# Batch-0 start-up: first chunk of the second adjacency half loaded, split and gathered early, with the first batch's ScalarE and VectorE work reordered

A Trainium2 kernel in raw Bass, reviewed for correctness before it was run.

## The reference

~~~python
import numpy as np
import jax
import jax.numpy as jnp
def _softmax(x, axis=-1):
    return jax.nn.softmax(x, axis=axis)
def _gelu(x):
    return jax.nn.gelu(x, approximate=True)
def _silu(x):
    return jax.nn.silu(x)
def _sigmoid(x):
    return jax.nn.sigmoid(x)
def _layernorm(x, axis=-1, eps=1e-05):
    m = jnp.mean(x, axis=axis, keepdims=True)
    v = jnp.var(x, axis=axis, keepdims=True)
    return (x - m) / jnp.sqrt(v + eps)
def _scatter_add(tgt, idx, src, axis=0):
    return tgt.at[idx].add(src)
def _segment_sum(src, seg, n):
    return jax.ops.segment_sum(src, seg, n)
kernel_name = 'mk_adj_resnorm_d2_adj_r2_101dca'
def setup_inputs(seed: int=0):
    np.random.seed(seed)
    _w = jnp.asarray
    def _rec_inputs():
        import jax
        import jax.numpy as jnp
        _gk = jax.random.key(seed)
        x = -0.0003929 + 0.9999 * jax.random.normal(jax.random.fold_in(_gk, 1), (8, 1024, 256), jnp.float32)
        _a = jax.random.bernoulli(jax.random.fold_in(_gk, 2), 0.015625, (8, 1024, 1024))
        _a = jnp.logical_or(_a, jnp.swapaxes(_a, -1, -2))
        _a = jnp.logical_or(_a, jnp.eye(1024, dtype=bool))
        _af = _a.astype(jnp.float32)
        _af = _af * jax.random.uniform(jax.random.fold_in(_gk, 3), (8, 1024, 1024), jnp.float32, 0.05, 1)
        adj = _af
        return (x, adj)
    x, adj = _rec_inputs()
    def _L0_gnn_setup():
        import jax, jax.numpy as jnp
        import numpy as np
        EPS = 1e-06
        key = jax.random.key(seed)
        k1, k2, k3 = jax.random.split(key, 3)
        B, N, F, O = (8, 2048, 256, 256)
        x = jax.random.normal(k1, (B, N, F), dtype=jnp.float32)
        adj = jax.random.uniform(k2, (B, N, N), dtype=jnp.float32)
        W = jax.random.normal(k3, (O, 2 * F), dtype=jnp.float32) * (1.0 / np.sqrt(2 * F))
        return {'x': x, 'adj': adj, 'W': W}
    _L0_gnn_all = _L0_gnn_setup()
    _L0_gnn_in = {k: v for k, v in _L0_gnn_all.items() if k in ('W',)}
    del _L0_gnn_all
    def _L1_gnn_setup():
        import jax, jax.numpy as jnp
        import numpy as np
        N = 4096
        F = 256
        C = 256
        key = jax.random.key(seed)
        k1, k2, k3 = jax.random.split(key, 3)
        X = jax.random.normal(k1, (1, N, F), dtype=jnp.float32)
        A = jax.random.uniform(k2, (1, N, N), dtype=jnp.float32)
        kernel = jax.random.normal(k3, (F, C), dtype=jnp.float32) * (1.0 / np.sqrt(F))
        bias = jnp.zeros((C,), dtype=jnp.float32)
        return {'X': X, 'A': A, 'kernel': kernel, 'bias': bias}
    _L1_gnn_all = _L1_gnn_setup()
    _L1_gnn_in = {k: v for k, v in _L1_gnn_all.items() if k in ('kernel', 'bias')}
    del _L1_gnn_all
    return {'x': x, 'adj': adj, 'L0_gnn_W': _L0_gnn_in['W'], 'L1_gnn_kernel': _L1_gnn_in['kernel'], 'L1_gnn_bias': _L1_gnn_in['bias']}
def reference(x, adj, L0_gnn_W, L1_gnn_kernel, L1_gnn_bias):
    import jax
    import jax.numpy as jnp
    def _L0_gnn_ref(x, adj, W):
        import jax, jax.numpy as jnp
        import numpy as np
        EPS = 1e-06
        deg = jnp.sum(adj, axis=-1, keepdims=True)
        agg = jnp.einsum('bij,bjf->bif', adj, x) / jnp.maximum(deg, EPS)
        cat = jnp.concatenate([x, agg], axis=2)
        out = jnp.einsum('bnf,of->bno', cat, W)
        return jax.nn.relu(out)
    def _L1_gnn_ref(X, A, kernel, bias):
        import jax, jax.numpy as jnp
        import numpy as np
        N = 4096
        F = 256
        C = 256
        Ah = A + jnp.eye(A.shape[-1], dtype=A.dtype)[None, :, :]
        dh = jax.lax.rsqrt(jnp.sum(Ah, axis=-1))
        An = dh[:, :, None] * Ah * dh[:, None, :]
        out = jnp.einsum('bnm,bmf,fc->bnc', An, X, kernel) + bias
        return jax.nn.relu(out)
    x = _layernorm(x + _L0_gnn_ref(x, adj, L0_gnn_W), axis=-1)
    x = _layernorm(x + _L1_gnn_ref(x, adj, L1_gnn_kernel, L1_gnn_bias), axis=-1)
    return x
_drawn_inputs = setup_inputs
def setup_inputs(seed=0):
    import zlib
    import numpy as np
    out = dict(_drawn_inputs(seed))
    spreads = {'L1_gnn_bias': (0.0, 0.1)}
    factors = {}
    for name, (base, spread) in spreads.items():
        noise = np.random.default_rng([zlib.crc32(name.encode()), seed]).standard_normal(out[name].shape)
        drawn = base * np.exp(spread * noise) if base else spread * noise
        out[name] = jnp.asarray(drawn.astype(out[name].dtype))
    for name, factor in factors.items():
        out[name] = (out[name] * factor).astype(out[name].dtype)
    return out
~~~

## The kernel before

This version passed the check below.

Parts that the change does not touch are left out, as marked.

~~~python
import concourse.bass as bass
from concourse import mybir
from contextlib import ExitStack
F32 = mybir.dt.float32
F32R = mybir.dt.float32r
ALU = mybir.AluOpType
ACT = mybir.ActivationFunctionType
P = 128
B, N, F = 8, 1024, 256
T = N // P
FT = F // P
H = 2
NH = N // H
TH = T // H
CH = 4
JC = T // CH
NB = 4
NR = 4
XP = 2
WARM = 12
LINE = 128
HALF = LINE // 8
PART = (slice(0, NH // 2), slice(NH // 2, NH))
DEG_EPS = 1e-6
LN_EPS = 1e-5
def gnn_two_layers(nc, adjT, adjN, x, x_first, xT, xt_first, w, k, bias, out):
    ctx = ExitStack()
    with ctx:
        def sb(name, shape, dt=F32, align=32):
            return ctx.enter_context(nc.sbuf_tensor(name, shape, dt, align_bytes=align))
        def sem(name):
            return ctx.enter_context(nc.semaphore(name))
        raw = sb("adj_raw", [P, H, T, NH], F32, LINE)
        a_hi = sb("adj_hi", [P, H * T * NH], F32R, LINE)
        a_lo = sb("adj_lo", [P, H * T * NH], F32R, LINE)
        x_hi = sb("x_hi", [P, T, F], F32R, LINE)
        x_lo = sb("x_lo", [P, T, F], F32R, LINE)
        xt_hi = sb("xt_hi", [P, T, FT, P], F32R, LINE)
        xt_lo = sb("xt_lo", [P, T, FT, P], F32R, LINE)
# ... lines 40 to 45 left out
        x1 = sb("x1", [P, T, F])
        nat = sb("adj_nat", [P, NR, N])
        diag = sb("adj_diag", [P, T, P])
        pad = sb("pad", [P, HALF], F32, LINE)
        w_hi = sb("w_hi", [P, 2, FT, F], F32R)
        w_lo = sb("w_lo", [P, 2, FT, F], F32R)
        k_hi = sb("k_hi", [P, FT, F], F32R)
        k_lo = sb("k_lo", [P, FT, F], F32R)
        bias_sb = sb("bias_sb", [P, F])
        u1 = sb("u1", [P, 2, F])
# ... lines 56 to 77 left out
        w_raw = x1[:, 0:2 * FT, :].rearrange("p (o f) c -> p o f c", o=2)
        k_raw = u1
        ring_a = ctx.enter_context(nc.psum_tensor("ring_a", [P, NB, 512], F32))
        ring_b = ctx.enter_context(nc.psum_tensor("ring_b", [P, NB, 512], F32))
# ... lines 82 to 85 left out
        x_first_loaded = [sem(f"x_first_loaded{h}") for h in range(H)]
        raw_first_loaded = [sem(f"raw_first_loaded{i}") for i in range(CH)]
        x_loaded = [sem(f"x_loaded{h}") for h in range(H)]
        raw_loaded = [[sem(f"raw_loaded{h}{i}") for i in range(CH)] for h in range(H)]
        nat_loaded = [sem(f"nat_loaded{i}") for i in range(NR)]
        x1_free = [sem(f"x1_free{h}") for h in range(H)]
        warm_ready = sem("warm_ready")
        ident_zero, ident_done = sem("ident_zero"), sem("ident_done")
        w_hi_done, w_lo_done = sem("w_hi_done"), sem("w_lo_done")
        k_hi_done, k_lo_done = sem("k_hi_done"), sem("k_lo_done")
        x0_loaded = sem("x0_loaded")
        x0_hi_done, x0_lo_done = sem("x0_hi_done"), sem("x0_lo_done")
        adj0_left_hi, adj0_right_hi = sem("adj0_left_hi"), sem("adj0_right_hi")
        x_first_hi, x_first_lo = sem("x_first_hi"), sem("x_first_lo")
        adj_first_hi, adj_first_lo = sem("adj_first_hi"), sem("adj_first_lo")
        x_hi_done, x_lo_done = sem("x_hi_done"), sem("x_lo_done")
        xt_hi_done, xt_lo_done = sem("xt_hi_done"), sem("xt_lo_done")
        xt_first_loaded = sem("xt_first_loaded")
        xt_first_hi, xt_first_lo = sem("xt_first_hi"), sem("xt_first_lo")
        early_clamped, early_rdeg = sem("early_clamped"), sem("early_rdeg")
        adj_hi_done, adj_lo_done = sem("adj_hi_done"), sem("adj_lo_done")
        diag_ready = sem("diag_ready")
        diag_hi_done, diag_lo_done = sem("diag_hi_done"), sem("diag_lo_done")
        deg_done, deg_read = sem("deg_done"), sem("deg_read")
        deg_clamped, rdeg_done = sem("deg_clamped"), sem("rdeg_done")
        agg_done, agg_hi_done, agg_lo_done = sem("agg_done"), sem("agg_hi_done"), sem("agg_lo_done")
        proj0_done, proj0_scaled, proj0_read = sem("proj0_done"), sem("proj0_scaled"), sem("proj0_read")
        resid0_done = sem("resid0_done")
# ... lines 114 to 135 left out
        block = ctx.enter_context(nc.Block())
        def xt_pieces(t, first, end):
            return t[:, first * T // XP:end * T // XP, :, :].rearrange("p t f c -> p (t f c)")
        def xt_pair(t, i):
            return t[:, i * JC:(i + 1) * JC, :, :].rearrange("p t f c -> p (t f c)")
        def xt_source(n, first, end):
            return xT[n, first:end].rearrange("q p m -> p q m")
        def xt_target(first, end):
            return xt_pieces(xt_raw, first, end).rearrange("p (q m) -> p q m", q=end - first)
        def x_half(t, h):
            return t[:, h * TH:(h + 1) * TH, :]
        def adj_block(t, h, j, i0, n):
            at = (h * T + j) * NH + i0
            return t[:, at:at + n]
# ... lines 150 to 165 left out
        def last_g1(f, i):
            return ring_b[:, FT + f, 0:NH // 2] if i == 0 else ring_a[:, 2 + f, 0:NH // 2]
        def proj1_bank(t):
            return ring_a[:, t % NB, 0:F]
        def last_proj1_bank(t):
            return ring_a[:, t % NB, 0:F] if t % NB < 2 else ring_b[:, t % NB - 2, 0:F]
        @block.sync
        def _(sp):
            def load_adj(n, h, chunks=range(CH)):
                for i in chunks:
                    sp.dma_start(raw[:, h, i * JC:(i + 1) * JC, :],
                                 adjT[n, h, i * JC:(i + 1) * JC].rearrange("j p m -> p j m")
                                 ).then_inc(raw_loaded[h][i], 16)
            def load_x(n, h):
                pairs = CH // H
                sp.dma_start(x_half(x_sb, h).rearrange("p (i t) c -> p i (t c)", i=pairs),
                             x[n, pairs * h:pairs * (h + 1)].rearrange("i p m -> p i m")
                             ).then_inc(x_loaded[h], 16)
            def load_rows(n, t):
                i = t % NR
                sp.dma_start(nat[:, i, :], adjN[n, :, t, :]).then_inc(nat_loaded[i], 16)
            def store(b, h):
                sp.wait_ge(out_done, b * H + h + 1)
                sp.dma_start(x_half(out[b], h), x_half(x1, h)).then_inc(x1_free[h], 16)
            sp.dma_start(x_sb[:, 0, :], x_first[0]).then_inc(x0_loaded, 16)
            sp.dma_start(raw[:, 0, 0, :], adjT[0, 0, 0]).then_inc(raw_first_loaded[0], 16)
            sp.dma_start(x_sb[:, 1, :], x_first[1]).then_inc(x_first_loaded[0], 16)
            sp.dma_start(raw[:, 0, 1, :], adjT[0, 0, 1]).then_inc(raw_loaded[0][0], 16)
            for i in range(1, CH):
                loaded = x_first_loaded[i // 2] if i % 2 == 0 else x_loaded[i // 2]
                sp.dma_start(x_pair(x_sb, i).rearrange("p t c -> p (t c)"), x[0, i]).then_inc(loaded, 16)
                sp.dma_start(raw[:, 0, JC * i, :], adjT[0, 0, JC * i]).then_inc(raw_first_loaded[i], 16)
                sp.dma_start(raw[:, 0, JC * i + 1, :],
                             adjT[0, 0, JC * i + 1]).then_inc(raw_loaded[0][i], 16)
            sp.dma_start(w_raw[:, 0], w[0]).then_inc(w_loaded[0], 16)
            sp.dma_start(xt_pair(xt_raw, 0), xt_first[0]).then_inc(xt_first_loaded, 16)
            sp.dma_start(xt_pair(xt_raw, 1), xt_first[1]).then_inc(xt0_loaded[0], 16)
            sp.dma_start(w_raw[:, 1], w[1]).then_inc(w_loaded[1], 16)
            load_rows(0, 0)
            load_adj(0, 1, [0])
            load_rows(0, 1)
            load_adj(0, 1, [1])
            for t in range(2, NR):
                load_rows(0, t)
            load_adj(0, 1, range(2, CH))
            sp.dma_start(xt_target(1, XP), xt_source(0, 1, XP)).then_inc(xt0_loaded[1], 16)
            sp.dma_start(k_raw[:], k).then_inc(k_loaded, 16)
            sp.dma_start(bias_sb[:], bias).then_inc(bias_loaded, 16)
            for t in range(NR, T):
                sp.wait_ge(deg_done, t - NR + 1)
                load_rows(0, t)
            def batch(b, more, first=False):
                if first:
                    sp.wait_ge(xt_lo_done, XP)
                    sp.dma_start(xt_target(0, XP), xt_source(1, 0, XP)).then_inc(xt_loaded, 16)
                    sp.wait_ge(resid0_done, TH // 2)
                    load_x(1, 0)
                    for h in range(H):
                        sp.wait_ge(diag_ready, h + 1)
                        load_adj(1, h)
                    sp.wait_ge(resid0_done, T // 2)
                    load_x(1, 1)
                else:
                    for h in range(H):
                        sp.wait_ge(diag_ready, b * H + h + 1)
                        load_adj(b + 1, h)
                    store(b - 1, 1)
                    for h in range(H):
                        sp.wait_ge(resid0_done, b * (T // 2) + TH // 2 * (h + 1))
                        load_x(b + 1, h)
                for t in range(NR):
                    sp.wait_ge(deg_done, b * T + NR + t + 1)
                    load_rows(b + 1, t)
                if more:
                    sp.wait_ge(xt_lo_done, b * XP + 2 * XP)
                    sp.dma_start(xt_target(0, XP), xt_source(b + 2, 0, XP)).then_inc(xt_loaded, 16)
                store(b, 0)
                for t in range(NR, T):
                    sp.wait_ge(deg_done, b * T + T + t - NR + 1)
                    load_rows(b + 1, t)
            batch(0, True, True)
# ... lines 247 to 268 left out
        def _(act):
            def copy(o, i):
                return nc.scalar.activation(o, i, ACT.Copy)
            def split_adj(n, h, i):
                act.wait_ge(raw_loaded[h][i], 16 * (n + 1))
                copy(adj_chunk(a_hi, h, i), raw_chunk(h, i)).then_inc(adj_hi_done, 1)
            def split_x(n, h):
                act.wait_ge(x_loaded[h], 16 * (n + 1))
                copy(x_half(x_hi, h), x_half(x_sb, h)).then_inc(x_hi_done, 1)
            def split_xt(i):
                copy(xt_pieces(xt_hi, i, i + 1), xt_pieces(xt_raw, i, i + 1)).then_inc(xt_hi_done, 1)
            def degree(n, t):
                act.wait_ge(nat_loaded[t % NR], 16 * (n * (T // NR) + t // NR + 1))
                nc.scalar.activation(nat[:, t % NR, :], nat[:, t % NR, :], ACT.Copy,
                                     accum_out=deg[:, t:t + 1]).then_inc(deg_done, 1)
            def read_agg(b, n):
                act.wait_ge(agg_done, b * 4 + n + 1)
                copy(gath(gath_hi, n), ring_b[:, n, :]).then_inc(agg_hi_done, 1)
            def read_g(b, n):
                act.wait_ge(g_done, b * 4 + n + 1)
                copy(gath(gath_hi, n), ring_b[:, n, :]).then_inc(g_hi_done, 1)
            def read_last_g1(b, n, f, i):
                act.wait_ge(g_done, b * 4 + n + 1)
                copy(gath(gath_hi, FT + f)[:, PART[i]], last_g1(f, i)).then_inc(g_hi_done, 1)
            def root(b, step, m):
                act.wait_ge(var_ready, b * 4 + step + 1)
# ... lines 295 to 320 left out
            def norm1(b, h, tiles=range(TH), final=True):
                act.wait_ge(nb_done, b * 4 + H + h + 1)
                for q in tiles:
                    t = h * TH + q
                    last = nc.scalar.activation(x1[:, t, :], x1[:, t, :], ACT.Identity,
                                                scale=rstd1[:, q:q + 1], bias=nb[:, q:q + 1])
                if final:
                    last.then_inc(out_done, 1)
            def diagonal(b, h):
                act.wait_ge(agg_done, b * 4 + FT * (h + 1))
                act.wait_ge(diag_ready, b * H + h + 1)
                copy(adj_diagonal(a_hi, h), diag[:, h * TH:(h + 1) * TH, :]).then_inc(diag_hi_done, 1)
            def split_next(b, halves):
                act.wait_ge(xt_loaded, 16 * (b + 1))
                act.wait_ge(proj0_done, b * T + T)
                for i in range(XP):
                    split_xt(i)
                act.wait_ge(agg_done, b * 4 + 4)
                for h in halves:
                    split_x(b + 1, h)
            def batch(b, more, first=False):
                if first:
                    act.wait_ge(xt0_loaded[1], 16)
                    split_xt(1)
                    diagonal(0, 0)
                    act.wait_ge(k_loaded, 16)
                    copy(k_hi[:], k_raw[:]).then_inc(k_hi_done, 1)
                    for t in range(NR, T - 2):
                        degree(b, t)
                    read_agg(b, 2)
                else:
                    scale_proj0(b, 0, [0])
                    degree(b, T - 2)
                    scale_proj0(b, 0, [1])
                    degree(b, T - 1)
                    scale_proj0(b, 0, [2, 3])
                    norm1(b - 1, 1)
                    read_agg(b, 2)
                root(b, 0, 2 * TH)
                read_agg(b, 3)
                if first:
                    for t in range(T - 2, T):
                        degree(b, t)
                norm0(b, 0)
                scale_proj0(b, 1)
                diagonal(b, 1)
                if first:
                    split_next(b, [0])
                root(b, 1, 2 * TH)
                norm0(b, 1)
                if not more:
                    finish(b)
                    return
                if first:
                    split_x(b + 1, 1)
                else:
                    split_next(b, range(H))
                read_g(b, 0)
                read_g(b, 1)
                split_adj(b + 1, 0, 0)
                split_adj(b + 1, 0, 1)
                read_g(b, 2)
                split_adj(b + 1, 0, 2)
                split_adj(b + 1, 0, 3)
                read_g(b, 3)
                split_adj(b + 1, 1, 0)
                root(b, 2, TH)
                for i in range(1, CH):
                    split_adj(b + 1, 1, i)
                norm1(b, 0)
                act.wait_ge(deg_read, b * H + H)
                for t in range(NR):
                    degree(b + 1, t)
                read_agg(b + 1, 0)
                read_agg(b + 1, 1)
                diagonal(b + 1, 0)
# ... lines 397 to 432 left out
                nc.scalar.activation(u_last[:, q, :], x1[:, TH + q, :], ACT.Copy, scale=-1.0 / (F * root_f),
                                     accum_out=shift16[:, q:q + 1]).then_inc(act_mean_done, 1)
                act.wait_ge(act_mean_done, q + 1)
                nc.scalar.activation(u_last[:, q, :], x1[:, TH + q, :], ACT.Square, scale=1.0 / root_f,
                                     bias=shift16[:, q:q + 1],
                                     accum_out=moments[:, q, 1:2]).then_inc(act_var_done, 1)
            nc.scalar.preload_act_table(ACT.Sqrt)
            act.wait_ge(raw_first_loaded[0], 16)
            copy(adj_block(a_hi, 0, 0, 0, NH // 2), raw[:, 0, 0, 0:NH // 2]).then_inc(adj0_left_hi, 1)
            act.wait_ge(x_first_loaded[0], 16)
            copy(x_hi[:, 1, :], x_sb[:, 1, :]).then_inc(x_first_hi, 1)
            act.wait_ge(raw_loaded[0][0], 16)
            copy(adj_block(a_hi, 0, 1, 0, NH), raw[:, 0, 1, :]).then_inc(adj_hi_done, 1)
            for i in range(1, CH):
                act.wait_ge(x_first_loaded[i // 2] if i % 2 == 0 else x_loaded[i // 2], 16)
                copy(x_pair(x_hi, i), x_pair(x_sb, i)).then_inc(x_first_hi if i % 2 == 0 else x_hi_done, 1)
                act.wait_ge(raw_first_loaded[i], 16)
                copy(adj_block(a_hi, 0, JC * i, 0, NH), raw[:, 0, JC * i, :]).then_inc(adj_first_hi, 1)
                act.wait_ge(raw_loaded[0][i], 16)
                copy(adj_block(a_hi, 0, JC * i + 1, 0, NH), raw[:, 0, JC * i + 1, :]).then_inc(adj_hi_done, 1)
            act.wait_ge(w_loaded[0], 16)
            copy(w_hi[:, 0], w_raw[:, 0]).then_inc(w_hi_done, 1)
            act.wait_ge(xt_first_loaded, 16)
            copy(xt_pair(xt_hi, 0), xt_pair(xt_raw, 0)).then_inc(xt_first_hi, 1)
            act.wait_ge(xt0_loaded[0], 16)
            copy(xt_pair(xt_hi, 1), xt_pair(xt_raw, 1)).then_inc(xt_hi_done, 1)
            act.wait_ge(w_loaded[1], 16)
            copy(w_hi[:, 1], w_raw[:, 1]).then_inc(w_hi_done, 1)
            degree(0, 0)
            for n in range(FT):
                read_agg(0, n)
            split_adj(0, 1, 0)
            degree(0, 1)
            act.wait_ge(early_rdeg, 1)
            scale_tiles(0, 0, [0, 1])
            split_adj(0, 1, 1)
            for t in range(2, NR):
                degree(0, t)
            split_adj(0, 1, 2)
            scale_proj0(0, 0, [2, 3])
            split_adj(0, 1, 3)
            batch(0, True, True)
            with act.Fori(1, B - 1) as b:
                batch(b, True)
            batch(B - 1, False)
        @block.vector
        def _(dve):
            def minus(o, a, hi):
                return nc.vector.tensor_tensor(o, a, hi.bitcast(F32), ALU.subtract)
            def split_adj(n, h, i):
                dve.wait_ge(adj_hi_done, n * H * CH + h * CH + i + 1)
                minus(adj_chunk(a_lo, h, i), raw_chunk(h, i), adj_chunk(a_hi, h, i)).then_inc(adj_lo_done, 1)
            def add_identity(h):
                flat = raw[:, :, :, :].rearrange("p h j m -> p (h j m)")
                nc.vector.tensor_tensor(diag[:, h * TH:(h + 1) * TH, :], adj_diagonal(flat, h),
                                        ident[:, :, :].to_broadcast([P, TH, P]),
                                        ALU.add).then_inc(diag_ready, 1)
            def split_x(n, h):
                dve.wait_ge(x_hi_done, n * H + h + 1)
                minus(x_half(x_lo, h), x_half(x_sb, h), x_half(x_hi, h)).then_inc(x_lo_done, 1)
            def split_xt(n, i):
                dve.wait_ge(xt_hi_done, n * XP + i + 1)
                minus(xt_pieces(xt_lo, i, i + 1), xt_pieces(xt_raw, i, i + 1),
                      xt_pieces(xt_hi, i, i + 1)).then_inc(xt_lo_done, 1)
            def read_agg(b, n):
                dve.wait_ge(agg_hi_done, b * 4 + n + 1)
                minus(gath(gath_lo, n), ring_b[:, n, :], gath(gath_hi, n)).then_inc(agg_lo_done, 1)
            def read_g(b, n):
                dve.wait_ge(g_hi_done, b * 4 + n + 1)
                minus(gath(gath_lo, n), ring_b[:, n, :], gath(gath_hi, n)).then_inc(g_lo_done, 1)
            def read_last_g1(b, n, f, i):
                dve.wait_ge(g_hi_done, b * 4 + n + 1)
                minus(gath(gath_lo, FT + f)[:, PART[i]], last_g1(f, i),
                      gath(gath_hi, FT + f)[:, PART[i]]).then_inc(g_lo_done, 1)
            def early_degrees():
# ... lines 508 to 526 left out
            def residual0(b, h, q):
# ... lines 528 to 535 left out
                if q == TH - 2:
                    last.then_inc(stats_done, 1)
            def add_layer0(b, h, pairs=range(0, TH, 2)):
                for q in pairs:
# ... lines 540 to 594 left out
            def stats_pair(b, h, q):
# ... lines 596 to 599 left out
                if q == TH - 2:
                    last.then_inc(stats_done, 1)
            def add_layer1(b, h, pairs=range(0, TH, 2)):
                for q in pairs:
# ... lines 604 to 632 left out
            def lower_x1s(b, h, tiles=range(TH)):
                for q in tiles:
                    t = h * TH + q
                    dve.wait_ge(x1s_hi_done, b * T + t + 1)
                    nc.vector.scalar_tensor_tensor(
                        x1s_lo[:, t, :], x1[:, t, :], dh[:, h, q:q + 1],
                        x1s_hi[:, t, :].bitcast(F32), ALU.mult, ALU.subtract).then_inc(x1s_lo_done, 1)
            def diagonal(b, h):
                dve.wait_ge(diag_hi_done, b * H + h + 1)
                minus(adj_diagonal(a_lo, h), diag[:, h * TH:(h + 1) * TH, :],
                      adj_diagonal(a_hi, h)).then_inc(diag_lo_done, 1)
            def batch(b, more, first=False):
                if first:
                    split_xt(0, 1)
                    add_layer0(b, 0, [2])
                    variances(b, 0, TH)
                    diagonal(0, 0)
                    read_agg(b, 2)
                    read_agg(b, 3)
                    inverse_roots(b, 0, 2 * TH, dh[:, 0, :], dh[:, 0, TH:2 * TH])
                    add_identity(1)
                    inverse_degrees(b, 1)
                    dve.wait_ge(k_hi_done, 1)
                    minus(k_lo[:], k_raw[:], k_hi[:]).then_inc(k_lo_done, 1)
                    lower_x1s(b, 0)
                else:
                    inverse_degrees(b, 0)
                    add_layer0(b, 0)
                    variances(b, 0, TH)
                    read_agg(b, 2)
                    inverse_roots(b, 0, 2 * TH, dh[:, 0, :], dh[:, 0, TH:2 * TH])
                    read_agg(b, 3)
                    lower_x1s(b, 0)
                    inverse_degrees(b, 1)
                add_layer0(b, 1)
                variances(b, 1, TH)
                inverse_roots(b, 1, 2 * TH, dh[:, 1, :], dh[:, 1, TH:2 * TH])
                if first:
                    split_xt(b + 1, 0)
                lower_x1s(b, 1)
                diagonal(b, 1)
                if first:
                    dve.wait_ge(bias_loaded, 16)
                if not more:
                    finish(b)
                    return
                if not first:
                    split_xt(b + 1, 0)
                split_xt(b + 1, 1)
                split_x(b + 1, 0)
                if not first:
                    split_x(b + 1, 1)
                read_g(b, 0)
                read_g(b, 1)
                if first:
                    split_x(b + 1, 1)
                split_adj(b + 1, 0, 0)
                split_adj(b + 1, 0, 1)
                read_g(b, 2)
                split_adj(b + 1, 0, 2)
                split_adj(b + 1, 0, 3)
                add_identity(0)
                if first:
                    add_layer1(b, 0, [0])
                    read_g(b, 3)
                    add_layer1(b, 0, [2])
                else:
                    add_layer1(b, 0)
                    read_g(b, 3)
                variances(b, 2, 0)
                split_adj(b + 1, 1, 0)
                inverse_roots(b, 2, TH, rstd1[:], rstd1[:])
                for i in range(1, CH):
# ... lines 706 to 714 left out
                inverse_roots(b, 3, TH, rstd1[:], rstd1[:])
                diagonal(b + 1, 0)
            def finish(b):
                read_g(b, 0)
# ... lines 719 to 735 left out
            dve.wait_ge(x0_loaded, 16)
            nc.vector.tensor_copy(x_hi[:, 0, :], x_sb[:, 0, :]).then_inc(x0_hi_done, 1)
            dve.wait_ge(x0_hi_done, 1)
            minus(x_lo[:, 0, :], x_sb[:, 0, :], x_hi[:, 0, :]).then_inc(x0_lo_done, 1)
            dve.wait_ge(raw_first_loaded[0], 16)
            nc.vector.tensor_copy(adj_block(a_hi, 0, 0, NH // 2, NH // 2),
                                  raw[:, 0, 0, NH // 2:NH]).then_inc(adj0_right_hi, 1)
            dve.wait_ge(adj0_left_hi, 1)
            dve.wait_ge(adj0_right_hi, 1)
            minus(adj_block(a_lo, 0, 0, 0, NH), raw[:, 0, 0, :],
                  adj_block(a_hi, 0, 0, 0, NH)).then_inc(adj_first_lo, 1)
            dve.wait_ge(x_first_hi, 1)
            minus(x_lo[:, 1, :], x_sb[:, 1, :], x_hi[:, 1, :]).then_inc(x_first_lo, 1)
            dve.wait_ge(adj_hi_done, 1)
            minus(adj_block(a_lo, 0, 1, 0, NH), raw[:, 0, 1, :],
                  adj_block(a_hi, 0, 1, 0, NH)).then_inc(adj_lo_done, 1)
            for i in range(1, CH):
                dve.wait_ge(x_first_hi if i % 2 == 0 else x_hi_done, i // 2 + 1)
                minus(x_pair(x_lo, i), x_pair(x_sb, i),
                      x_pair(x_hi, i)).then_inc(x_first_lo if i % 2 == 0 else x_lo_done, 1)
                dve.wait_ge(adj_first_hi, i)
                minus(adj_block(a_lo, 0, JC * i, 0, NH), raw[:, 0, JC * i, :],
                      adj_block(a_hi, 0, JC * i, 0, NH)).then_inc(adj_first_lo, 1)
                dve.wait_ge(adj_hi_done, i + 1)
                minus(adj_block(a_lo, 0, JC * i + 1, 0, NH), raw[:, 0, JC * i + 1, :],
                      adj_block(a_hi, 0, JC * i + 1, 0, NH)).then_inc(adj_lo_done, 1)
            dve.wait_ge(w_hi_done, 1)
            minus(w_lo[:, 0], w_raw[:, 0], w_hi[:, 0]).then_inc(w_lo_done, 1)
            dve.wait_ge(xt_first_hi, 1)
            minus(xt_pair(xt_lo, 0), xt_pair(xt_raw, 0), xt_pair(xt_hi, 0)).then_inc(xt_first_lo, 1)
            dve.wait_ge(xt_hi_done, 1)
            minus(xt_pair(xt_lo, 1), xt_pair(xt_raw, 1), xt_pair(xt_hi, 1)).then_inc(xt_lo_done, 1)
            dve.wait_ge(w_hi_done, 2)
            minus(w_lo[:, 1], w_raw[:, 1], w_hi[:, 1]).then_inc(w_lo_done, 1)
            for n in range(FT):
                read_agg(0, n)
            dve.wait_ge(ident_done, 1)
            add_identity(0)
            split_adj(0, 1, 0)
            early_degrees()
            sum_layer0(0, 0, 0)
            split_adj(0, 1, 1)
            residual0(0, 0, 0)
            inverse_degrees(0, 0, 2)
            for i in range(2, CH):
                split_adj(0, 1, i)
            batch(0, True, True)
            with dve.Fori(1, B - 1) as b:
                batch(b, True)
            batch(B - 1, False)
        @block.tensor
        def _(pe):
            def product(o, parts, first=True, final=True):
                for i, (lhi, llo, rhi, rlo) in enumerate(parts):
                    last_part = final and i == len(parts) - 1
                    nc.tensor.matmul(o, lhi, rhi, start=(first and i == 0), stop=False)
                    nc.tensor.matmul(o, lhi, rlo, start=False, stop=False)
                    last = nc.tensor.matmul(o, llo, rhi, start=False, stop=last_part)
                return last
            def spread(o, hi, lo, h, f, j, rows=slice(0, NH)):
                cols = slice(f * P, (f + 1) * P)
                i0, n = rows.start, rows.stop - rows.start
                return product(o, [(hi[:, j, cols], lo[:, j, cols], adj_block(a_hi, h, j, i0, n),
                                    adj_block(a_lo, h, j, i0, n))], j == 0, j == T - 1)
            def gather_first(b, sources):
                for j in sources:
                    if j % JC == 0:
                        pe.wait_ge(adj_lo_done, b * H * CH + j // JC + 1)
                    if j % TH == 0:
                        pe.wait_ge(x_lo_done, b * H + j // TH + 1)
                    for f in range(FT):
                        last = spread(ring_b[:, f, :], x_hi, x_lo, 0, f, j)
                        if j == T - 1:
                            last.then_inc(agg_done, 1)
            def gather_start():
                pe.wait_ge(warm_ready, 1)
                for _ in range(WARM):
                    nc.tensor.matmul(ring_a[:, 0, 0:F], x1s_hi[:, 0, 0:P], x1s_hi[:, 0, :],
                                     start=True, stop=True)
                for j in range(T):
                    i = j // JC
                    a_at, x_at = adj_block(a_hi, 0, j, 0, NH), x_hi[:, j, :]
                    if j == 0:
                        pe.wait_ge(x0_hi_done, 1)
                        pe.wait_ge(adj0_left_hi, 1)
                        pe.wait_ge(adj0_right_hi, 1)
                    elif j == 1:
                        pe.wait_ge(x_first_hi, 1)
                        pe.wait_ge(adj_hi_done, 1)
                    elif j % JC == 0:
                        pe.wait_ge(x_first_hi if j % TH == 0 else x_hi_done, j // TH + 1)
                        pe.wait_ge(adj_first_hi, i)
                    else:
                        pe.wait_ge(adj_hi_done, i + 1)
                    for f in range(FT):
                        nc.tensor.matmul(ring_b[:, f, :], x_at[:, f * P:(f + 1) * P], a_at,
                                         start=(j == 0), stop=False)
                    if j == 0:
                        pe.wait_ge(x0_lo_done, 1)
                    elif j == 1:
                        pe.wait_ge(x_first_lo, 1)
                    elif j % JC == 0:
                        pe.wait_ge(x_first_lo if j % TH == 0 else x_lo_done, j // TH + 1)
                    for f in range(FT):
                        nc.tensor.matmul(ring_b[:, f, :], x_lo[:, j, f * P:(f + 1) * P], a_at,
                                         start=False, stop=False)
                    pe.wait_ge(adj_first_lo if j % JC == 0 else adj_lo_done, i + 1)
                    for f in range(FT):
                        last = nc.tensor.matmul(ring_b[:, f, :], x_at[:, f * P:(f + 1) * P],
                                                adj_block(a_lo, 0, j, 0, NH), start=False, stop=(j == T - 1))
                        if j == T - 1:
                            last.then_inc(agg_done, 1)
            def gather_second(b, f):
                for j in range(T):
                    if f == 0 and j % JC == 0:
                        pe.wait_ge(adj_lo_done, b * H * CH + CH + j // JC + 1)
                    last = spread(ring_b[:, FT + f, :], x_hi, x_lo, 1, f, j)
                last.then_inc(agg_done, 1)
            def gather_second_both(b):
                for i in range(CH):
                    pe.wait_ge(adj_lo_done, b * H * CH + CH + i + 1)
                    for f in range(FT):
                        for j in range(i * JC, (i + 1) * JC):
                            last = spread(ring_b[:, FT + f, :], x_hi, x_lo, 1, f, j)
                        if i == CH - 1:
                            last.then_inc(agg_done, 1)
            def project_x(t):
                product(ring_a[:, t % NB, 0:F],
                        [(xt_hi[:, t, f, :], xt_lo[:, t, f, :], w_hi[:, 0, f, :], w_lo[:, 0, f, :])
# ... lines 865 to 870 left out
            def propagate(b, h, f, sources):
                for j in sources:
                    if h == 0 and f == 0:
                        pe.wait_ge(x1s_lo_done, b * T + j + 1)
                    last = spread(ring_b[:, FT * h + f, :], x1s_hi, x1s_lo, h, f, j)
                if sources[-1] == T - 1:
                    last.then_inc(g_done, 1)
            def propagate_last(f, i, sources):
                for j in sources:
                    last = spread(last_g1(f, i), x1s_hi, x1s_lo, 1, f, j, PART[i])
                if sources[-1] == T - 1:
                    last.then_inc(g_done, 1)
            def project1(t, bank=proj1_bank):
                cols = slice(t * P, (t + 1) * P)
                product(bank(t), [(gath_hi[:, f, cols], gath_lo[:, f, cols], k_hi[:, f, :], k_lo[:, f, :])
                                  for f in range(FT)]).then_inc(proj1_done, 1)
            def batch(b, more, first=False):
                if first:
                    pe.wait_ge(w_lo_done, 1)
# ... lines 890 to 927 left out
                propagate(b, 1, 0, range(TH, T))
                pe.wait_ge(k_lo_done, 1)
                pe.wait_ge(g_lo_done, b * 4 + 2)
                for t in range(TH):
# ... lines 932 to 968 left out
def kernel(x, adj, L0_gnn_W, L1_gnn_kernel, L1_gnn_bias):
# ... lines 970 to 987 left out
    ins = [nc.dram_tensor(name, a.shape, F32, kind="ExternalInput").ap() for name, a in arrays.items()]
    out = nc.dram_tensor("out", (B, P, T, F), F32, kind="ExternalOutput").ap()
# ... lines 990 to 993 left out
~~~

## The change

The first gather of batch 0 is starved by DMA, so the author loads blocks j=0 and j=1 of the second row half early. `gather_start` multiplies them into `ring_b` banks 2 and 3 while the `x` tiles for j=0,1 are already on chip. `gather_second_both` then covers only chunks 1 to 3. In the first batch the remaining splits, aggregate reads, degree sums, diagonal update and `k_lo` split move so that the engines stall less, and the PE warm-up grows to 14 matmuls.

~~~diff
--- before.py
+++ after.py
@@ -16,9 +16,9 @@
 JC = T // CH
 NB = 4
 NR = 4
 XP = 2
-WARM = 12
+WARM = 14
 LINE = 128
 HALF = LINE // 8
 PART = (slice(0, NH // 2), slice(NH // 2, NH))
 DEG_EPS = 1e-6
@@ -97,8 +97,10 @@
         x0_hi_done, x0_lo_done = sem("x0_hi_done"), sem("x0_lo_done")
         adj0_left_hi, adj0_right_hi = sem("adj0_left_hi"), sem("adj0_right_hi")
         x_first_hi, x_first_lo = sem("x_first_hi"), sem("x_first_lo")
         adj_first_hi, adj_first_lo = sem("adj_first_hi"), sem("adj_first_lo")
+        corner_loaded = sem("corner_loaded")
+        corner_hi, corner_lo = sem("corner_hi"), sem("corner_lo")
         x_hi_done, x_lo_done = sem("x_hi_done"), sem("x_lo_done")
         xt_hi_done, xt_lo_done = sem("xt_hi_done"), sem("xt_lo_done")
         xt_first_loaded = sem("xt_first_loaded")
         xt_first_hi, xt_first_lo = sem("xt_first_hi"), sem("xt_first_lo")
@@ -188,10 +190,12 @@
                 sp.wait_ge(out_done, b * H + h + 1)
                 sp.dma_start(x_half(out[b], h), x_half(x1, h)).then_inc(x1_free[h], 16)
             sp.dma_start(x_sb[:, 0, :], x_first[0]).then_inc(x0_loaded, 16)
             sp.dma_start(raw[:, 0, 0, :], adjT[0, 0, 0]).then_inc(raw_first_loaded[0], 16)
+            sp.dma_start(raw[:, 1, 0, :], adjT[0, 1, 0]).then_inc(corner_loaded, 16)
             sp.dma_start(x_sb[:, 1, :], x_first[1]).then_inc(x_first_loaded[0], 16)
-            sp.dma_start(raw[:, 0, 1, :], adjT[0, 0, 1]).then_inc(raw_loaded[0][0], 16)
+            for h in range(H):
+                sp.dma_start(raw[:, h, 1, :], adjT[0, h, 1]).then_inc(raw_loaded[h][0], 16)
             for i in range(1, CH):
                 loaded = x_first_loaded[i // 2] if i % 2 == 0 else x_loaded[i // 2]
                 sp.dma_start(x_pair(x_sb, i).rearrange("p t c -> p (t c)"), x[0, i]).then_inc(loaded, 16)
                 sp.dma_start(raw[:, 0, JC * i, :], adjT[0, 0, JC * i]).then_inc(raw_first_loaded[i], 16)
@@ -201,14 +205,14 @@
             sp.dma_start(xt_pair(xt_raw, 0), xt_first[0]).then_inc(xt_first_loaded, 16)
             sp.dma_start(xt_pair(xt_raw, 1), xt_first[1]).then_inc(xt0_loaded[0], 16)
             sp.dma_start(w_raw[:, 1], w[1]).then_inc(w_loaded[1], 16)
             load_rows(0, 0)
-            load_adj(0, 1, [0])
-            load_rows(0, 1)
             load_adj(0, 1, [1])
-            for t in range(2, NR):
+            for t in range(1, NR):
                 load_rows(0, t)
-            load_adj(0, 1, range(2, CH))
+                if t == 1:
+                    load_adj(0, 1, [2])
+            load_adj(0, 1, [3])
             sp.dma_start(xt_target(1, XP), xt_source(0, 1, XP)).then_inc(xt0_loaded[1], 16)
             sp.dma_start(k_raw[:], k).then_inc(k_loaded, 16)
             sp.dma_start(bias_sb[:], bias).then_inc(bias_loaded, 16)
             for t in range(NR, T):
@@ -344,11 +348,12 @@
                     split_xt(1)
                     diagonal(0, 0)
                     act.wait_ge(k_loaded, 16)
                     copy(k_hi[:], k_raw[:]).then_inc(k_hi_done, 1)
-                    for t in range(NR, T - 2):
-                        degree(b, t)
+                    degree(b, NR)
                     read_agg(b, 2)
+                    read_agg(b, 3)
+                    degree(b, NR + 1)
                 else:
                     scale_proj0(b, 0, [0])
                     degree(b, T - 2)
                     scale_proj0(b, 0, [1])
@@ -356,10 +361,11 @@
                     scale_proj0(b, 0, [2, 3])
                     norm1(b - 1, 1)
                     read_agg(b, 2)
                 root(b, 0, 2 * TH)
-                read_agg(b, 3)
-                if first:
+                if not first:
+                    read_agg(b, 3)
+                else:
                     for t in range(T - 2, T):
                         degree(b, t)
                 norm0(b, 0)
                 scale_proj0(b, 1)
@@ -438,12 +444,15 @@
                                      accum_out=moments[:, q, 1:2]).then_inc(act_var_done, 1)
             nc.scalar.preload_act_table(ACT.Sqrt)
             act.wait_ge(raw_first_loaded[0], 16)
             copy(adj_block(a_hi, 0, 0, 0, NH // 2), raw[:, 0, 0, 0:NH // 2]).then_inc(adj0_left_hi, 1)
+            act.wait_ge(corner_loaded, 16)
+            copy(adj_block(a_hi, 1, 0, 0, NH), raw[:, 1, 0, :]).then_inc(corner_hi, 1)
             act.wait_ge(x_first_loaded[0], 16)
             copy(x_hi[:, 1, :], x_sb[:, 1, :]).then_inc(x_first_hi, 1)
-            act.wait_ge(raw_loaded[0][0], 16)
-            copy(adj_block(a_hi, 0, 1, 0, NH), raw[:, 0, 1, :]).then_inc(adj_hi_done, 1)
+            for h in range(H):
+                act.wait_ge(raw_loaded[h][0], 16)
+                copy(adj_block(a_hi, h, 1, 0, NH), raw[:, h, 1, :]).then_inc(adj_hi_done, 1)
             for i in range(1, CH):
                 act.wait_ge(x_first_loaded[i // 2] if i % 2 == 0 else x_loaded[i // 2], 16)
                 copy(x_pair(x_hi, i), x_pair(x_sb, i)).then_inc(x_first_hi if i % 2 == 0 else x_hi_done, 1)
                 act.wait_ge(raw_first_loaded[i], 16)
@@ -460,18 +469,17 @@
             copy(w_hi[:, 1], w_raw[:, 1]).then_inc(w_hi_done, 1)
             degree(0, 0)
             for n in range(FT):
                 read_agg(0, n)
-            split_adj(0, 1, 0)
+            split_adj(0, 1, 1)
             degree(0, 1)
             act.wait_ge(early_rdeg, 1)
             scale_tiles(0, 0, [0, 1])
-            split_adj(0, 1, 1)
+            split_adj(0, 1, 2)
             for t in range(2, NR):
                 degree(0, t)
-            split_adj(0, 1, 2)
+            split_adj(0, 1, 3)
             scale_proj0(0, 0, [2, 3])
-            split_adj(0, 1, 3)
             batch(0, True, True)
             with act.Fori(1, B - 1) as b:
                 batch(b, True)
             batch(B - 1, False)
@@ -645,16 +653,14 @@
                 if first:
                     split_xt(0, 1)
                     add_layer0(b, 0, [2])
                     variances(b, 0, TH)
-                    diagonal(0, 0)
                     read_agg(b, 2)
                     read_agg(b, 3)
                     inverse_roots(b, 0, 2 * TH, dh[:, 0, :], dh[:, 0, TH:2 * TH])
+                    diagonal(0, 0)
                     add_identity(1)
                     inverse_degrees(b, 1)
-                    dve.wait_ge(k_hi_done, 1)
-                    minus(k_lo[:], k_raw[:], k_hi[:]).then_inc(k_lo_done, 1)
                     lower_x1s(b, 0)
                 else:
                     inverse_degrees(b, 0)
                     add_layer0(b, 0)
@@ -666,8 +672,11 @@
                     inverse_degrees(b, 1)
                 add_layer0(b, 1)
                 variances(b, 1, TH)
                 inverse_roots(b, 1, 2 * TH, dh[:, 1, :], dh[:, 1, TH:2 * TH])
+                if first:
+                    dve.wait_ge(k_hi_done, 1)
+                    minus(k_lo[:], k_raw[:], k_hi[:]).then_inc(k_lo_done, 1)
                 if first:
                     split_xt(b + 1, 0)
                 lower_x1s(b, 1)
                 diagonal(b, 1)
@@ -743,21 +752,25 @@
             dve.wait_ge(adj0_left_hi, 1)
             dve.wait_ge(adj0_right_hi, 1)
             minus(adj_block(a_lo, 0, 0, 0, NH), raw[:, 0, 0, :],
                   adj_block(a_hi, 0, 0, 0, NH)).then_inc(adj_first_lo, 1)
+            dve.wait_ge(corner_hi, 1)
+            minus(adj_block(a_lo, 1, 0, 0, NH), raw[:, 1, 0, :],
+                  adj_block(a_hi, 1, 0, 0, NH)).then_inc(corner_lo, 1)
             dve.wait_ge(x_first_hi, 1)
             minus(x_lo[:, 1, :], x_sb[:, 1, :], x_hi[:, 1, :]).then_inc(x_first_lo, 1)
-            dve.wait_ge(adj_hi_done, 1)
-            minus(adj_block(a_lo, 0, 1, 0, NH), raw[:, 0, 1, :],
-                  adj_block(a_hi, 0, 1, 0, NH)).then_inc(adj_lo_done, 1)
+            for h in range(H):
+                dve.wait_ge(adj_hi_done, h + 1)
+                minus(adj_block(a_lo, h, 1, 0, NH), raw[:, h, 1, :],
+                      adj_block(a_hi, h, 1, 0, NH)).then_inc(adj_lo_done, 1)
             for i in range(1, CH):
                 dve.wait_ge(x_first_hi if i % 2 == 0 else x_hi_done, i // 2 + 1)
                 minus(x_pair(x_lo, i), x_pair(x_sb, i),
                       x_pair(x_hi, i)).then_inc(x_first_lo if i % 2 == 0 else x_lo_done, 1)
                 dve.wait_ge(adj_first_hi, i)
                 minus(adj_block(a_lo, 0, JC * i, 0, NH), raw[:, 0, JC * i, :],
                       adj_block(a_hi, 0, JC * i, 0, NH)).then_inc(adj_first_lo, 1)
-                dve.wait_ge(adj_hi_done, i + 1)
+                dve.wait_ge(adj_hi_done, H + i)
                 minus(adj_block(a_lo, 0, JC * i + 1, 0, NH), raw[:, 0, JC * i + 1, :],
                       adj_block(a_hi, 0, JC * i + 1, 0, NH)).then_inc(adj_lo_done, 1)
             dve.wait_ge(w_hi_done, 1)
             minus(w_lo[:, 0], w_raw[:, 0], w_hi[:, 0]).then_inc(w_lo_done, 1)
@@ -768,18 +781,17 @@
             dve.wait_ge(w_hi_done, 2)
             minus(w_lo[:, 1], w_raw[:, 1], w_hi[:, 1]).then_inc(w_lo_done, 1)
             for n in range(FT):
                 read_agg(0, n)
+            split_adj(0, 1, 1)
             dve.wait_ge(ident_done, 1)
             add_identity(0)
-            split_adj(0, 1, 0)
             early_degrees()
             sum_layer0(0, 0, 0)
-            split_adj(0, 1, 1)
+            split_adj(0, 1, 2)
             residual0(0, 0, 0)
             inverse_degrees(0, 0, 2)
-            for i in range(2, CH):
-                split_adj(0, 1, i)
+            split_adj(0, 1, 3)
             batch(0, True, True)
             with dve.Fori(1, B - 1) as b:
                 batch(b, True)
             batch(B - 1, False)
@@ -813,47 +825,58 @@
                     nc.tensor.matmul(ring_a[:, 0, 0:F], x1s_hi[:, 0, 0:P], x1s_hi[:, 0, :],
                                      start=True, stop=True)
                 for j in range(T):
                     i = j // JC
-                    a_at, x_at = adj_block(a_hi, 0, j, 0, NH), x_hi[:, j, :]
-                    if j == 0:
-                        pe.wait_ge(x0_hi_done, 1)
-                        pe.wait_ge(adj0_left_hi, 1)
-                        pe.wait_ge(adj0_right_hi, 1)
-                    elif j == 1:
-                        pe.wait_ge(x_first_hi, 1)
-                        pe.wait_ge(adj_hi_done, 1)
-                    elif j % JC == 0:
-                        pe.wait_ge(x_first_hi if j % TH == 0 else x_hi_done, j // TH + 1)
-                        pe.wait_ge(adj_first_hi, i)
-                    else:
-                        pe.wait_ge(adj_hi_done, i + 1)
-                    for f in range(FT):
-                        nc.tensor.matmul(ring_b[:, f, :], x_at[:, f * P:(f + 1) * P], a_at,
-                                         start=(j == 0), stop=False)
-                    if j == 0:
-                        pe.wait_ge(x0_lo_done, 1)
-                    elif j == 1:
-                        pe.wait_ge(x_first_lo, 1)
-                    elif j % JC == 0:
-                        pe.wait_ge(x_first_lo if j % TH == 0 else x_lo_done, j // TH + 1)
-                    for f in range(FT):
-                        nc.tensor.matmul(ring_b[:, f, :], x_lo[:, j, f * P:(f + 1) * P], a_at,
-                                         start=False, stop=False)
-                    pe.wait_ge(adj_first_lo if j % JC == 0 else adj_lo_done, i + 1)
-                    for f in range(FT):
-                        last = nc.tensor.matmul(ring_b[:, f, :], x_at[:, f * P:(f + 1) * P],
-                                                adj_block(a_lo, 0, j, 0, NH), start=False, stop=(j == T - 1))
-                        if j == T - 1:
-                            last.then_inc(agg_done, 1)
+                    x_at = x_hi[:, j, :]
+                    for h in range(H if i == 0 else 1):
+                        a_at, rows = adj_block(a_hi, h, j, 0, NH), ring_b[:, FT * h:FT * h + FT, :]
+                        if j == 0 and h == 0:
+                            pe.wait_ge(x0_hi_done, 1)
+                            pe.wait_ge(adj0_left_hi, 1)
+                            pe.wait_ge(adj0_right_hi, 1)
+                        elif j == 0:
+                            pe.wait_ge(corner_hi, 1)
+                        elif j == 1:
+                            pe.wait_ge(x_first_hi, 1)
+                            pe.wait_ge(adj_hi_done, h + 1)
+                        elif j % JC == 0:
+                            pe.wait_ge(x_first_hi if j % TH == 0 else x_hi_done, j // TH + 1)
+                            pe.wait_ge(adj_first_hi, i)
+                        else:
+                            pe.wait_ge(adj_hi_done, H + i)
+                        for f in range(FT):
+                            nc.tensor.matmul(rows[:, f, :], x_at[:, f * P:(f + 1) * P], a_at,
+                                             start=(j == 0), stop=False)
+                        if j == 0:
+                            pe.wait_ge(x0_lo_done, 1)
+                        elif j == 1:
+                            pe.wait_ge(x_first_lo, 1)
+                        elif j % JC == 0:
+                            pe.wait_ge(x_first_lo if j % TH == 0 else x_lo_done, j // TH + 1)
+                        for f in range(FT):
+                            nc.tensor.matmul(rows[:, f, :], x_lo[:, j, f * P:(f + 1) * P], a_at,
+                                             start=False, stop=False)
+                        if j == 0 and h == 1:
+                            pe.wait_ge(corner_lo, 1)
+                        elif j == 1:
+                            pe.wait_ge(adj_lo_done, h + 1)
+                        elif j % JC == 0:
+                            pe.wait_ge(adj_first_lo, i + 1)
+                        else:
+                            pe.wait_ge(adj_lo_done, H + i)
+                        for f in range(FT):
+                            last = nc.tensor.matmul(rows[:, f, :], x_at[:, f * P:(f + 1) * P],
+                                                    adj_block(a_lo, h, j, 0, NH), start=False, stop=(j == T - 1))
+                            if j == T - 1:
+                                last.then_inc(agg_done, 1)
             def gather_second(b, f):
                 for j in range(T):
                     if f == 0 and j % JC == 0:
                         pe.wait_ge(adj_lo_done, b * H * CH + CH + j // JC + 1)
                     last = spread(ring_b[:, FT + f, :], x_hi, x_lo, 1, f, j)
                 last.then_inc(agg_done, 1)
             def gather_second_both(b):
-                for i in range(CH):
+                for i in range(1, CH):
                     pe.wait_ge(adj_lo_done, b * H * CH + CH + i + 1)
                     for f in range(FT):
                         for j in range(i * JC, (i + 1) * JC):
                             last = spread(ring_b[:, FT + f, :], x_hi, x_lo, 1, f, j)
~~~

## The check

The check is the build for the chip, then a run in the instruction-level simulator with its race detector on. The run must end, and the outputs must be finite and agree with the reference within bounds. The ways it can end:

A. it passes
B. a data race: two accesses to the same memory (SBUF, PSUM or DRAM) that nothing orders, a PSUM bank conflict among them
C. a semaphore race: a wait that different increments can meet, or an increment or clear that is not ordered with a wait and can change what the wait sees
D. deadlock or hang: instructions wait on each other for ever, whether the build finds the cycle, the simulator stops, or the run times out
E. NaN or inf turns up in an output or on the way
F. wrong values: finite, but they differ from the reference by more than the check allows
G. a read of memory that was never written or still holds another tile's data, or an access out of bounds
H. the build refuses the kernel: no space, an operand or instruction that the hardware rules do not allow, or a check of the builder such as low-precision accumulation
I. the chip stops the program with an error

## The review, before the run

Highest risk: the shared counters whose order of increments changed.

**`adj_hi_done`.** ScalarE now counts (h0,j1)=1, (h1,j1)=2, then i=1..3 gives 3, 4, 5. `split_adj(0,1,1..3)` gives 6, 7, 8. The total for batch 0 is still 8 = H*CH, so the formula for later batches holds. VectorE waits `h + 1`, then `H + i` = 3, 4, 5. Inside `split_adj` it waits 4+i+1 = 6, 7, 8. Each matches its producer.

**`adj_lo_done`.** VectorE uses the same order and the same values. PE waits `h + 1` at j=1, `H + i` at odd j≥3, and 6, 7, 8 in `gather_second_both`. All match.

**`adj_first_lo`.** j=0 gives 1 and i=1..3 give 2..4. PE waits `i + 1`. For j=0, h=0 the branch falls through to `j % JC == 0` and waits 1, which is right.

**`corner_loaded`, `corner_hi`, `corner_lo`.** Each has one increment. PE waits `corner_hi` before a_hi(1,0) and `corner_lo` before a_lo(1,0).

**`raw_loaded[1][0]`.** The j=1 block brings it to 16, and `load_adj(1, 1)` brings it to 32, which `split_adj(1,1,0)` expects. That reload waits `diag_ready` 2. By then VectorE has passed read_agg 2 and 3, which depend on PE having consumed the corner, so raw(1,0..1) has no reader left. SP still loads each half-1 chunk exactly once: j=0 and j=1 separately, then [1], [2], [3].

**PSUM.** Banks 2 and 3 of `ring_b` get `start=(j == 0)` once per f. They stay open through `gather_start`, since stop is set only at j=T-1, and are continued by `spread` with j≥2, hence without start. The other shown writers up to then (warm-up, `project_x`) use `ring_a`. By the Trainium skill page "PSUM — Partial Sum Buffer", start clears written-bits for its own bank only, so banks 0 and 1 are not disturbed. ScalarE and VectorE read banks 0 and 1 meanwhile. `agg_done` gets two increments in `gather_start`, because at j=7 the h loop is `range(1)`, and two in `gather_second_both`. The total is 4.

**Start-up cycles.** ScalarE runs left half, corner, x1, two j=1 blocks, then i. VectorE waits for these in the same order. SP issues all the loads involved without a wait. VectorE's earlier `split_adj(0,1,1)` needs ScalarE's split, which follows read_agg 0 and 1; VectorE reads those as well. Split 2 still follows `scale_tiles` on ScalarE and `sum_layer0` on VectorE. Split 3 on ScalarE now precedes `scale_proj0(0,0,[2,3])` and no longer depends on its waits; the scaling now stands behind split 3's load, which SP issues without a wait.

**First batch.** ScalarE takes read_agg 3 before `root`. In `gather_second_both` the only waits are `adj_lo_done`, and the last precedes both f=0 and f=1 of the final chunk, so `agg_done` 4 follows 3 without help from ScalarE. `root` needs `variances`, which VectorE issues before read_agg 2. Degrees remain in the order 4, 5, 6, 7, so the `deg_done` thresholds and `nat` slots hold.

**`diagonal(0, 0)` on VectorE** now follows `inverse_roots`. It still waits `diag_hi_done`, which ScalarE raises after `agg_done` 2, so PE has finished its old a_lo reads. It precedes `lower_x1s(b, 0)`, which propagation needs anyway.

**Least trusted: the late `k_lo`.** `k_raw = u1`, so a layer-0 write to `u1` would now spoil it. However, `sum_layer0(0, 0, 0)`, `residual0(0, 0, 0)` and `add_layer0(b, 0, [2])` already ran before the old `k_lo`, with the k DMA unordered against the first two. Writes to `u1` there would have raced or given wrong values in the version that passed. Layer-1 use needs `project1`, which follows `pe.wait_ge(k_lo_done, 1)`. VectorE raises `k_lo_done` before `lower_x1s(b, 1)`, so PE cannot be stuck on it. Some layer-0 bodies and PE's first-batch call order are not shown, which leaves a residue of doubt.

**Also safe.** `rows[:, f, :]` is ordinary slicing of a slice. Shapes and dtypes equal those already used. Three more semaphores stay, by the visible count, within the 256 on the core, of which some are reserved. The h=1 diagonal lies in j=4..7, away from the corner. The sums keep their terms; only their timing and the order of some additions change.

A 88, B 4, C 1, D 3, E 0.5, F 2, G 0.5, H 1, I 0.
Forecast: A.

## The result

The version passed the check. It also gave the right result on a Trainium2 chip.

## Which parts matter

Each of these was run through the same check:

- the change without its part at lines 192 to 351 (from `sp.dma_start(x_sb[:, 1, :], x_first[1]).then_inc(x_first_loaded[0], 16`) of the kernel before: deadlocked ("DeadlockException: Deadlock detected! / simulate(): machine quiescent with 43 timeline(s) still parked — deadlock: /   core 0 I-1659: parked on DeviceAcquire { device: Engine { engine: PE, component: WAIT_STAGE }, role: OTHER, parts: DeviceParts { mask: 65535, mode: 0 } }")
- the change without its part at lines 670 to 759 (from `if first:`) of the kernel before: failed with a data race ("RaceCondition: Single-core race (core 0) / READ(adj_raw) without proper synchronization with prior op WRITE(adj_raw) that updates raw_loaded01 to 16, but this READ only waited on raw_loaded01 >= 0. The prior op is SDMA packets on HWDGE queue of SP (qSPDynamicHW) engines 0,1,2,3,4,5,6,7,8,9,10,11,12,13,14,15 (#8 on engine 0). / Prior Instruction I-60 :  SP DMACopy out=[dt.float32@adj_raw_set+1536:[[8192, 128], [1, 512]]] in=[dt.float32@adjT_set+196608:[[512, 128], [1, 512]]] queue=qSPDynamicHW mode=Copy oob_is_err=True cce_op=AluOpType.bypass single_packe")
- the change without its part at lines 772 to 855 (from `dve.wait_ge(ident_done, 1)`) of the kernel before: failed with a data race ("RaceCondition: Single-core race (core 0) / READ(adj_hi) without proper synchronization with prior op WRITE(adj_hi) which is Activation instruction #8, but this READ is only synchronized with Activation instructions through #7. / Prior Instruction I-367 : ACT Activation wait:S[raw_loaded01]>=16 out=[dt.float32r@adj_hi_set+1536:[[8192, 128], [1, 512]]] in=[dt.float32@adj_raw_set+1536:[[8192, 128], [1, 512]], 0, 1, 0] func=ActivationFunctionType.Copy  update:S[adj_hi_done]++1")

## Why

The change holds because every counter it re-sequenced was renumbered on all sides, and because each early block has a semaphore or a count of its own.

**`adj_hi_done` and `adj_lo_done`.** ScalarE's start-up increments `adj_hi_done` for (h0, j1), (h1, j1), then for odd j=3, 5, 7. The values are 1, 2, then 3, 4, 5, and `split_adj(0, 1, 1..3)` brings 6, 7, 8. Batch 0 therefore still ends at H*CH = 8, so the later formula `n * H * CH + h * CH + i + 1` keeps its meaning. The consumers moved to `h + 1` and `H + i`. A stale `i + 1` would ask for 2 at j=3, and (h1, j1) already meets that.

Two runs show this slip.
- Without the VectorE part, the detector reports a read of `adj_raw` at offset 1536 = 3·512, block (0, 3), that "only waited on raw_loaded01 >= 0". A count of 2 proves that `raw_loaded[1][0]` arrived, and nothing about `raw_loaded[0][1]`.
- Without the part that holds PE's `gather_start`, a read of `adj_hi` at the same block is ordered only through Activation #7. Counting from the left-half copy, #7 is the j=2 block copy that `adj_first_hi` covers, and #8 is the missing j=3 copy.

The reports as quoted do not name the reader. VectorE and PE follow from which waits were reverted.

**The corner chain.** SP loads with `.then_inc(corner_loaded, 16)`. ScalarE waits and raises `corner_hi`, VectorE waits and raises `corner_lo`, and PE waits for both. The run without the part at lines 192 to 351 deadlocks. That span takes in the corner load, inserted just ahead of the quoted line. ScalarE then stops at `act.wait_ge(corner_loaded, 16)`, right after its left-half copy. VectorE and PE stop at their `corner_hi` waits, which come later than everything they can still run. This is a missing increment, not a cycle.

The same span also holds the moved `read_agg(b, 3)`. The later `if not first:` stays, so batch 0 would have lost that read as well. ScalarE stops before it reaches that place, so the lost read plays no part in this deadlock.

**`raw_loaded[1][0]`.** The corner has its own semaphore, so this one counts only the j=1 block: 16 in batch 0 and 32 after the next load. Had both loads incremented it, batch 0 alone would reach 32 and the wait for batch 1 would pass early (not run). The Trainium skill, "DMA: Bandwidth & Descriptors", warns that two DMAs in flight on one semaphore can meet a wait together.

**`ring_b` banks 2 and 3.** NH = 512 fp32 fills one 2 KiB bank per f, and `start=(j == 0)` falls once in each. The continuation is `for i in range(1, CH)`, so `spread` sees j≥2 and never passes start. The Trainium skill, "PSUM — Partial Sum Buffer", confines the clear to the bank written, so banks 0 and 1 keep their sums. Using start only for h=0 would leave stale written-bits in banks 2 and 3 to decide between adding and overwriting (not run).

**`agg_done`.** At j=7 the h loop is `range(1)`, so `gather_start` gives two increments and `gather_second_both` two more, as before.

**Reordered first batch.** The passing run covers the moves of `read_agg(b, 3)`, `diagonal(0, 0)` and `k_lo`. `k_lo_done` is still raised before `lower_x1s(b, 1)`, and PE has `pe.wait_ge(k_lo_done, 1)` in its batch; the lines that call `project1` are not shown.

**Not settled.** Each omitted part is a bundle, so no run tests `WARM`, the later `diagonal(0, 0)`, the later `k_lo` or the earlier `read_agg(b, 3)` alone. No timing is given, so whether the start-up became faster is unknown.

## On a chip

The PSUM skill page says that the state that earlier kernels leave in PSUM's written-bits persists across executes. In the shown gather code each `ring_b` bank gets a first matmul with start, so its sums do not depend on that state. The result reports a right output on a Trainium2 chip, which is consistent with this but does not test it apart.

## The review in hindsight

The forecast was right. The step that decided it was counting the shared counters: "(h0,j1)=1, (h1,j1)=2, then i=1..3 gives 3, 4, 5", matched against `H + i` on VectorE and PE. Two of the runs with a part left out fail at exactly these waits, at block (0, 3). The one-increment count for `corner_loaded` is the place behind the third run.

The review gave its least trust to the later `k_lo`. That was reasonable, since `u1` is shared and some layer-0 bodies were not available to check. The passing run closes it, though no run tests it alone.

One argument leaves a link unsaid. For the reload of `raw`, "PE having consumed the corner" does not by itself free `raw`, because the shown PE code does not read `raw`. The link is that PE's waits on `corner_lo` and `adj_lo_done` stand behind VectorE's last reads of those blocks, and ScalarE's copies come before those. The conclusion stands.

## What to carry to other kernels

When a new producer step is slipped into the middle of a counted semaphore's sequence, recount every later wait on every consumer engine: a stale threshold can be met one increment early, by the new step, and in two runs here that showed up as a race on the next block. Check also that the total per trip is unchanged, so that the steady-state loop formulas still hold. Give a block loaded early a semaphore or a count of its own, and confirm that its increment exists, since a wait on it without that increment stops every engine behind it.
